# A change to a kernel

A Trainium2 kernel in raw Bass. Each change is traced through the code before it is run; then its result is given, and at the end why.

## The inputs

From the reference program:

~~~python
kernel_name = 'mk_gnn_preln_d2_gnn_r8_42a9e3'
~~~

The reference program's inputs, by name, type and shape:

~~~text
x: float32 [6250, 128]
src: int32 [106250]
dst: int32 [106250]
edge_attr_64: float32 [106250, 64]
edge_weight: float32 [106250]
L0_gnn_W: float32 [128, 128]
L0_gnn_b_lin: float32 [128]
L0_gnn_alpha: float32 [1, 4, 64]
L0_gnn_bias: float32 [128]
L1_gnn_We1: float32 [64, 128]
L1_gnn_be1: float32 [128]
L1_gnn_We2: float32 [128, 128]
L1_gnn_be2: float32 [128]
L1_gnn_Wt: float32 [1, 128]
L1_gnn_bt: float32 [128]
L1_gnn_Wn1: float32 [256, 128]
L1_gnn_bn1: float32 [128]
L1_gnn_Wn2: float32 [128, 128]
L1_gnn_bn2: float32 [128]
~~~

## The kernel

This version passes the check below. Parts that the changes do not touch are left out, as marked.

~~~python
from contextlib import ExitStack
import concourse.bass as bass
from concourse import mybir
from concourse.alu_op_type import AluOpType as ALU
P = 128
N = 6250
E = 106250
CH = 128
EC = 64
HEADS = 4
HC = CH // HEADS
SH = 2
NB = (N + P - 1) // P
NPAD = NB * P
UA = 3
UNITS_A = -(-NB // UA)
X_PARTS = [(0, 1), (1, 2), (2, 4), (4, 6), (6, 8), (8, 11), (11, 14), (14, UNITS_A)]
UB = 4
UNITS = -(-NB // UB)
TG = 4
GE = TG * P
RG = 8
HALF = RG // 2
GROUPS = -(-E // (GE * RG)) * RG
TILES = GROUPS * TG
ROUNDS = GROUPS // RG
EPAD = TILES * P
RT = RG * TG
ACCW = (N + P + P - 1) // P * P
BIG = 1.0e38
EPS = 1e-5
LCOL = 5
RW = CH + SH
FW = CH + HEADS
Q4 = P // TG
RING = 3 * RG
SPAN_SIZES = [HALF] + [RG] * (ROUNDS - 1) + [HALF]
SPANS = [(sum(SPAN_SIZES[:r]), z) for r, z in enumerate(SPAN_SIZES)]
TURNS = len(SPANS)
RAW_TURNS = 2
WCOL = 4 * SH * (RT + 2)
CARRY = WCOL + 2 * SH * (RT + 2)
# ... lines 43 to 50 stand in the diff
WORK1 = UNITS + RAW1
PROJ_SLOTS = 3
LINE_SLOTS = 3
ACT_BATCH = 16
ACT_TURNS = 4
ACT_ROUND = P // ACT_TURNS
ACT_TILES0 = [SPANS[r][0] * TG + 1 for r in range(ACT_TURNS + 2, TURNS, ACT_TURNS)]
SHORT = E // P
EMPTY = range(SHORT, TILES)
BATCH = 16
ENDS = [max(0, N - max(0, E - (g + 1) * GE)) // P if g < GROUPS - 1 else NB for g in range(GROUPS)]
FIRST_END = next(g for g in range(GROUPS) if ENDS[g] > 0)
PARTS = GROUPS - FIRST_END
CUTS = [0] + ENDS[FIRST_END:]
assert all(0 < y - x <= TG for x, y in zip(CUTS, CUTS[1:]))
LAST, CLOSE = TURNS - 1, TURNS - 2
STAGES = [0, SPANS[LAST][0] - FIRST_END, PARTS]
assert STAGES == [0, 9, 13] and SPANS[CLOSE][1] == RG
PART_SLOTS = 4
ACT_ROWS = 4
ACT_STEP = P // ACT_ROWS
ACT_TILES = [g * TG for g in range(ACT_STEP + 2, GROUPS, ACT_STEP)]
assert sum(SPAN_SIZES) == GROUPS and all(z % HALF == 0 for z in SPAN_SIZES)
def gnn_layers(nc, a, out, table1, table2, table3):
    fp32, bf16, i32 = mybir.dt.float32, mybir.dt.bfloat16, mybir.dt.int32
    ACT = mybir.ActivationFunctionType
    AX = mybir.AxisListType
    ds = bass.ds
    ctx = ExitStack()
    with ctx:
        ctx.enter_context(nc.allow_non_contiguous_dma(reason="columns of 128 numbers"))
        def sb(name, shape, dt=fp32, st=ctx):
            return st.enter_context(nc.sbuf_tensor(name, shape, dt))
        def sem(name):
            return ctx.enter_context(nc.semaphore(name))
        pair = [ctx.enter_context(nc.psum_tensor(f"pair{n}", [P, 2, 512], fp32)) for n in range(2)]
        upper = [ctx.enter_context(nc.psum_tensor(f"bank{n}", [P, 512], fp32)) for n in range(4, 8)]
        bank = [pair[n // 2][:, n % 2, :] for n in range(4)] + [b[:, :] for b in upper]
        both_sums = [pair[n][:, :, :] for n in range(2)]
        row_sums = [bank[0], bank[2]]
        stat_sums = [bank[1], bank[3]]
        x_rows = sb("x_rows", [P, NB, CH])
        feat = sb("feat", [P, NB, FW])
        logit = feat[:, :, CH:]
        acc2 = sb("acc2", [P, 2, ACCW])
        acc = acc2[:, 0, :]
        acc_w = acc2[:, 1, :]
        ident = sb("ident", [P, P])
        iota_row = sb("iota_row", [P, P])
        iota_col = sb("iota_col", [P, 1])
        iota_int = sb("iota_int", [P, P], i32)
        iota_cint = sb("iota_cint", [P, 1], i32)
        eps_col = sb("eps_col", [P, 1])
        dst_rel = sb("dst_rel", [P, TILES])
        dst_first = sb("dst_first", [1, TILES], i32)
        index = sb("index", [P, TILES], i32)
        onehot = sb("onehot", [P, 2, TG, P])
        count = sb("count", [P, NB])
        bn2_all = sb("bn2_all", [P, CH])
        wn2 = sb("wn2", [P, CH])
        x1_out = sem("x1_out")
        first_in, idx_in, dst_in, rel_done = (sem(n) for n in ("first_in", "idx_in", "dst_in", "rel_done"))
        with ExitStack() as st:
            rows0 = sb("rows0", [P, RING * TG, RW], st=st)
            spare = rows0[:, GROUPS % RING * TG:RING * TG, :].rearrange("p t c -> p (t c)")
            spare_after = GROUPS - GROUPS % RING
            sums_t, top, den = (spare[:, o * NB:(o + m) * NB].rearrange("p (b c) -> p b c", b=NB) for o, m in ((0, LCOL + SH), (8, HEADS), (12, HEADS)))
            parts = spare[:, 16 * NB:24 * NB].rearrange("p (k b c) -> p k b c", k=2, b=NB)
            part = spare[:, 24 * NB:24 * NB + PART_SLOTS * TG * CH].rearrange("p (k m c) -> p k m c", k=PART_SLOTS, c=CH)
            own_scale, sum_scale = parts[:, 1], parts[:, 0]
            rows_x = sb("rows_x", [P, LINE_SLOTS, RW], st=st)
            line_index = sb("line_index", [1, (len(LINE_TILES) + 1) * P], i32, st)
            bias_all = sb("bias_all", [P, CH], st=st)
            dst_int = sb("dst_int", [P, TILES], i32, st)
            act_index0 = dst_int[0:1, 0:len(ACT_TILES0) * P]
            first_all = sb("first_all", [P, TILES], i32, st)
            dn = sb("dn", [SH * (RT + 2) - 2, 2, P + 2], i32, st)
            line = sb("line", [SH * (RT + 2) - 2, P + 2], st=st)
            wide = [SH * (RT + 2) - 2, P]
            ends = sb("ends", wide, st=st)
            pen_f = sb("pen_f", wide, st=st)
            pen_b = sb("pen_b", wide, st=st)
            head_pen = sb("head_pen", wide, st=st)
            tail_pen = sb("tail_pen", wide, st=st)
            row_pen = sb("row_pen", [SH * (RT + 2) - 2, 2], st=st)
# ... lines 136 to 143 stand in the diff
            select = sb("select", [1, SH, P], st=st)
            select_w = sb("select_w", [1, SH, P], st=st)
            factor = sb("factor", [P, 1], st=st)
            factor_w = sb("factor_w", [P, 1], st=st)
            edge_w = sb("edge_w", [P, 2, RT, LCOL], st=st)
            sizes = sorted({z for _, z in SPANS})
            pens = {z: sb(f"pens{z}", [1, 2, SH * (z * TG + 2)], st=st) for z in sizes}
            edge_of = {z: sb(f"edge_of{z}", [1, 2, SH * (z * TG + 2)], st=st) for z in sizes}
            runs = {z: sb(f"runs{z}", [1, 2, SH * (z * TG + 2)], st=st) for z in sizes}
            lg_cols = {z: sb(f"lg_cols{z}", [P, SH * (z * TG + 2)], st=st) for z in sizes}
            normed = sb("normed", [P, 2, UA, CH], st=st)
            feats_t = sb("feats_t", [P, 2, UA * P], st=st)
            moments0 = sb("moments0", [P, WORK * UA, 6], st=st)
            mean_var0 = sb("mean_var0", [P, WORK * UA, 2], st=st)
            rows_w = moments0[:, :, :].rearrange("p m s -> p (m s)")[:, 0:2 * RW].rearrange("p (k c) -> p k c", k=2)
            std0 = sb("std0", [P, WORK * UA], st=st)
            rstd0 = sb("rstd0", [P, WORK * UA], st=st)
            shift0 = sb("shift0", [P, WORK * UA], st=st)
            w0 = sb("w0", [P, CH], st=st)
            w0_t = sb("w0_t", [P, CH], st=st)
# ... lines 164 to 170 stand in the diff
                sem(n) for n in ("w_in", "alpha_in", "blin_in", "const_set", "iota_done", "sel_done"))
            w_t, w_tc, blin_done, wa_done, wa_copied, ba_ready = (sem(n) for n in ("w_t", "w_tc", "blin_done", "wa_done", "wa_copied", "ba_ready"))
            moments_in, mean_done, std0_done, rstd_in, norm_done, normed_in, turned, copied, projected, rows_done, logits_in, table_out = (
                sem(n) for n in ("moments_in", "mean_done", "std0_done", "rstd_in", "norm_done", "normed_in", "turned", "copied", "projected", "rows_done",
                                 "logits_in", "table_out"))
            zero_done, w2_in, raw_idx_in, own_t, own_in = (sem(n) for n in ("zero_done", "w2_in", "raw_idx_in", "own_t", "own_in"))
            def starts(w):
                return min(w * UA, NB) if w < UNITS_A else (w - UNITS_A) * UA
            def size(w):
                return (NB - (UNITS_A - 1) * UA) if w == UNITS_A - 1 else UA
            def ahead(w):
                return sum(size(v) for v in range(w))
            def taken(w):
                s = slice(starts(w), starts(w) + size(w))
                return x_rows[:, s, :] if w < UNITS_A else rows0[:, s, 0:CH]
            def given(w):
                s = slice(starts(w), starts(w) + size(w))
                return feat[:, s, :] if w < UNITS_A else rows0[:, s, :]
            def width(w):
                return FW if w < UNITS_A else RW
            def kept(w):
                return slice(w * UA, w * UA + size(w))
            def product(w):
                return bank[4 + w % 3][:, 0:size(w) * width(w)].rearrange("p (m n) -> p m n", n=width(w))
            def converted(r):
                last = (SPANS[r][0] + SPANS[r][1]) * TG
                return UNITS_A + -(-last // UA)
            bias_in, biased, dn_used, set_done, sc = (
                sem(n) for n in ("bias_in", "biased", "dn_used", "set_done", "sc"))
            dn_in = [sem(f"dn_in{q}") for q in range(2)]
            (pen_ready, pen_turned, lg_kept, lg_turned, seg_ready, ends_turned, rows_ready, carry_turned, delta_ready, spread, shift_ready,
             top_ready, w_ready, w_turned, ew_ready, factor_done) = (
                sem(n) for n in ("pen_ready", "pen_turned", "lg_kept", "lg_turned", "seg_ready", "ends_turned", "rows_ready", "carry_turned",
                                 "delta_ready", "spread", "shift_ready", "top_ready", "w_ready", "w_turned", "ew_ready", "factor_done"))
            oh0, scaled0, agg0, acc0 = (sem(n) for n in ("oh0", "scaled0", "agg0", "acc0"))
            half_in = [sem(f"half_in{s}") for s in range(RING // HALF)]
            line_in = [sem(f"line_in{s}") for s in range(LINE_SLOTS)]
            line_index_in = sem("line_index_in")
            act_row_in = [sem(f"act_row_in{s}") for s in range(2)]
            act_index0_in = sem("act_index0_in")
            sw_t, b_chain, e_in, e_done, s_t, cb_ready, ca_ready, owned, own, sums_kept, parted, mixed, count_kept, tail_in = (
                sem(n) for n in ("sw_t", "b_chain", "e_in", "e_done", "s_t", "cb_ready", "ca_ready", "owned", "own", "sums_kept", "parted", "mixed",
                                 "count_kept", "tail_in"))
            def blocks_of(u):
                return slice(CUTS[u], CUTS[u + 1])
            def spread_of(u):
                return CUTS[u + 1] - CUTS[u]
            def heads(v):
                return v.rearrange("p b (h c) -> p b h c", c=HC)
            def per_head(v, u, n):
                return v[:, blocks_of(u), 0:n].unsqueeze(3).broadcast_to([P, spread_of(u), n, HC])
            def block_rows(b, u):
                return b[:, 0:spread_of(u) * P].rearrange("p (m c) -> p m c", c=CH)
            def stage(i):
                return slice(CUTS[STAGES[i]], CUTS[STAGES[i + 1]])
            def stage_of(u):
                return next(i for i in range(2) if u < STAGES[i + 1])
            turns_taken = ["t0", "t1", "t2", "t3", "t4", "t5", "t6", "t7", "t8", "s0", "s1", "s2", "s3", "t9", "t10", "t11", "t12",
                           "s4", "s5", "s6", "s7", "s8", "s9", "s10", "s11", "s12"]
            def stat_bank(u):
                return bank[6 + turns_taken.index(f"t{u}") % 2]
            def sum_bank(u):
                return bank[6 + turns_taken.index(f"s{u}") % 2]
            def tiles(r):
                return SPANS[r][1] * TG
            def pitch(r):
                return tiles(r) + 2
            def lines(r):
                return SH * pitch(r) - 2
            def groups(r):
                return range(SPANS[r][0], SPANS[r][0] + SPANS[r][1])
            def gathered_until(g):
                own = [n for n in range((g // HALF + 1) * HALF * TG) if n // TG % RING // HALF == g % RING // HALF and n not in LINE_TILES and n not in ACT_TILES0 and n not in EMPTY]
                return 16 * len(own)
            def line_total(j):
                return 16 * P * (j // LINE_SLOTS + 1)
            def row_of(n):
                if n in LINE_TILES:
                    return rows_x[:, LINE_TILES.index(n) % LINE_SLOTS, :]
                if n in ACT_TILES0:
                    return rows_w[:, ACT_TILES0.index(n) % 2, :]
                return rows0[:, n % (RING * TG), :]
            def ring_parts(r):
                n, end = SPANS[r][0] * TG, (SPANS[r][0] + SPANS[r][1]) * TG
                cuts = sorted({n, end, *(x for x in range(n, end) if x % (RING * TG) == 0), *(x + d for x in LINE_TILES + ACT_TILES0 for d in (0, 1) if n <= x + d < end)})
# ... lines 256 to 262 left out
            def first_sync(sp):
# ... lines 264 to 267 left out
                def halo(r):
                    at = sum(SH * pitch(q) for q in range(r))
                    sp.dma_start(dn[0:lines(r), r % 2, :], a["dst_halo"][at:at + lines(r), :]).then_inc(dn_in[r % 2], 16)
                regs = [sp.alloc_register(f"line{q}") for q in range(BATCH)]
                def line(j):
                    if j >= LINE_SLOTS:
                        sp.wait_ge(agg0, LINE_TILES[j - LINE_SLOTS] // TG + 1)
# ... lines 275 to 300 left out
                for j in range(len(LINE_TILES)):
                    line(j)
                sp.wait_ge(agg0, SHORT // TG - RING + 1)
                for o in range(0, E % P, BATCH):
                    fill = min(BATCH, E % P - o)
                    sp.load(regs[0:fill], line_index[0:1, len(LINE_TILES) * P + o:len(LINE_TILES) * P + o + fill])
# ... lines 307 to 313 left out
            def first_gpsimd(gp):
# ... lines 315 to 323 left out
                for n in range(RAW):
                    gp.indirect_dma_start(rows0[:, n, 0:CH], None, a["x"],
                                          bass.IndirectOffsetOnAxis(index[:, n:n + 1], 0)).then_inc(half_in[n // (TG * HALF)], 16)
                gp.wait_ge(idx_in, 16)
                gp.wait_ge(table_out, 16 * UNITS_A)
                for g in range(RAW // TG, GROUPS):
                    if g >= RING:
                        gp.wait_ge(agg0, g - RING + 1)
                    for n in range(g * TG, (g + 1) * TG):
                        if n not in LINE_TILES and n not in ACT_TILES0 and n not in EMPTY:
                            gp.indirect_dma_start(rows0[:, n % (RING * TG), :], None, table1,
                                                  bass.IndirectOffsetOnAxis(index[:, n:n + 1], 0)).then_inc(half_in[g % RING // HALF], 16)
# ... lines 336 to 339 left out
                def own_term(u):
                    gp.wait_ge(owned, u + 1)
                    gp.wait_ge(mixed, u + 1)
                    gp.tensor_tensor(x_rows[:, blocks_of(u), 0:SH * HC], x_rows[:, blocks_of(u), 0:SH * HC], feat[:, blocks_of(u), 0:SH * HC],
                                     ALU.add).then_inc(own, 1)
# ... lines 345 to 352 left out
            def first_vector(dve):
                regs = [dve.alloc_register(f"first0_{q}") for q in range(HALF * TG)]
# ... lines 355 to 370 left out
                def statistics(w):
# ... lines 372 to 374 left out
                    if w >= UNITS_A:
                        for s in range(starts(w) // (TG * HALF), (starts(w) + size(w) - 1) // (TG * HALF) + 1):
                            dve.wait_ge(half_in[s], 16 * TG * HALF)
# ... lines 378 to 388 left out
                def evacuate(w):
# ... lines 390 to 393 left out
                    dve.tensor_tensor(given(w), product(w), bias_ext[:, 0:width(w)].unsqueeze(1).broadcast_to([P, size(w), width(w)]),
                                      ALU.add).then_inc(rows_done, 1)
# ... lines 396 to 436 left out
                def scan_rows(r):
# ... lines 438 to 440 left out
                    note(dve.tensor_tensor_scan(fore[0:n, :], pen_f[0:n, :], bank[4][0:n, 0:P], -BIG, ALU.add, ALU.max))
                    settle()
                    dve.tensor_tensor_scan(seg_max[0:n, ::-1], pen_b[0:n, ::-1], fore[0:n, ::-1], -BIG, ALU.add, ALU.max).then_inc(seg_ready, 1)
                def scan_row_ends(r):
# ... lines 445 to 448 left out
                    dve.tensor_tensor_scan(runs[z][:, 0, :], pens[z][:, 0, :], edge_of[z][:, 0, :], -BIG, ALU.add, ALU.max).then_inc(rows_ready, 1)
                    dve.tensor_tensor_scan(runs[z][:, 1, ::-1], pens[z][:, 1, ::-1], edge_of[z][:, 1, ::-1], -BIG, ALU.add, ALU.max).then_inc(rows_ready, 1)
# ... lines 451 to 456 left out
                def full_maxima(r):
                    n = lines(r)
                    dve.wait_ge(carry_turned, r + 1)
                    note(dve.scalar_tensor_tensor(with_prev[0:n, :], head_pen[0:n, :], bank[5][0:n, CARRY:CARRY + 1], seg_max[0:n, :], ALU.add, ALU.max))
                    settle()
                    note(dve.scalar_tensor_tensor(top0[0:n, :], tail_pen[0:n, :], bank[5][0:n, CARRY + 1:CARRY + 2], with_prev[0:n, :], ALU.add, ALU.max))
                    settle()
                    dve.tensor_tensor(shifted[0:n, :], bank[4][0:n, 0:P], top0[0:n, :], ALU.subtract).then_inc(shift_ready, 1)
                    dve.tensor_tensor(weights[0:n, 1, :], top0[0:n, :], ends[0:n, :], ALU.mult).then_inc(top_ready, 1)
                def first_of(g):
                    dve.load(regs, dst_first[0:1, g * TG:(g + HALF) * TG])
                    return [dve.snap(v, min_val=0, max_val=N) for v in regs]
                def rescale(r, at):
                    dve.wait_ge(factor_done, 2 * (r + 1))
                    note(dve.tensor_scalar(acc[:, ds(at[0], 1)], acc[:, ds(at[0], 1)], factor[:, 0:1], None, ALU.mult))
                    note(dve.tensor_scalar(acc_w[:, ds(at[0], 1)], acc_w[:, ds(at[0], 1)], factor_w[:, 0:1], None, ALU.mult))
# ... lines 473 to 475 left out
                def add(n, v):
                    if n:
                        dve.wait_ge(acc0, n)
                    dve.tensor_tensor(acc2[:, :, ds(v, P)], acc2[:, :, ds(v, P)], both_sums[n // TG % 2][:, :, n % TG * P:(n % TG + 1) * P],
                                      ALU.add).then_inc(acc0, 1)
                def sum_group(g, at):
                    dve.wait_ge(agg0, g + 1)
                    for t in range(TG):
                        if g + 2 < GROUPS:
                            mask((g + 2) * TG + t)
                        add(g * TG + t, at[t])
# ... lines 487 to 505 left out
                at = first_of(0)
                dve.wait_ge(zero_done, 2 * ZERO_PARTS + 1)
                dve.wait_ge(own_in, UNITS_A)
                rescale(0, at)
# ... lines 510 to 514 left out
                def gather_stats(u):
                    dve.wait_ge(sw_t, u + 1)
                    dve.tensor_reduce(sums_t[:, blocks_of(u), 0:LCOL], block_rows(stat_bank(u), u).rearrange("p b (t c) -> p b c t", t=TG)[:, :, 0:LCOL, :],
                                      AX.X, ALU.add).then_inc(sums_kept, 1)
                def maxima_of(i):
                    s = stage(i)
                    dve.wait_ge(sums_kept, STAGES[i + 1])
                    link(dve.tensor_tensor(top[:, s, :], sums_t[:, s, SH + 1:], logit[:, s, :], ALU.max))
                    dve.tensor_tensor(parts[:, 0, s, :], sums_t[:, s, SH + 1:], top[:, s, :], ALU.subtract).then_inc(e_in, 1)
                    dve.tensor_tensor(parts[:, 1, s, :], logit[:, s, :], top[:, s, :], ALU.subtract).then_inc(e_in, 1)
                    dve.tensor_copy(count[:, s], sums_t[:, s, SH:SH + 1].rearrange("p b o -> p (b o)")).then_inc(count_kept, 1)
                def shares(i):
                    s = stage(i)
                    m = s.stop - s.start
                    dve.wait_ge(e_done, i + 1)
                    dve.tensor_tensor(den[:, s, 0:SH], sums_t[:, s, 0:SH], sum_scale[:, s, 0:SH], ALU.mult).then_inc(b_chain, 1)
                    link(dve.tensor_tensor(den[:, s, SH:], sums_t[:, s, SH:SH + 1].broadcast_to([P, m, SH]), sum_scale[:, s, SH:], ALU.mult))
                    linked[0] += 1
                    dve.wait_ge(b_chain, linked[0])
                    link(dve.tensor_tensor(den[:, s, :], den[:, s, :], own_scale[:, s, :], ALU.add))
                    link(dve.reciprocal(den[:, s, :], den[:, s, :]))
                    dve.tensor_tensor(own_scale[:, s, :], own_scale[:, s, :], den[:, s, :], ALU.mult).then_inc(cb_ready, 1)
                    dve.tensor_tensor(sum_scale[:, s, :], sum_scale[:, s, :], den[:, s, :], ALU.mult).then_inc(ca_ready, 1)
                def scaled_sums(u):
                    dve.wait_ge(ca_ready, stage_of(u) + 1)
                    dve.wait_ge(s_t, u + 1)
                    if u >= PART_SLOTS:
                        dve.wait_ge(mixed, u - PART_SLOTS + 1)
                    dve.tensor_tensor(heads(part[:, u % PART_SLOTS, 0:spread_of(u)]), heads(block_rows(sum_bank(u), u)), per_head(sum_scale, u, HEADS),
                                      ALU.mult).then_inc(parted, 1)
                def mix(u):
                    dve.wait_ge(parted, u + 1)
                    dve.tensor_tensor(x_rows[:, blocks_of(u), :], x_rows[:, blocks_of(u), :], part[:, u % PART_SLOTS, 0:spread_of(u)], ALU.add).then_inc(mixed, 1)
                for r in range(1, LAST):
                    span = groups(r - 1)
                    for k, g in enumerate(span):
                        if k and k % HALF == 0:
                            at = first_of(g)
                        sum_group(g, at[k % HALF * TG:(k % HALF + 1) * TG])
                        if g < NB:
                            dve.tensor_tensor(x_rows[:, g, :], x_rows[:, g, :], bias_all[:, :], ALU.add).then_inc(biased, 1)
                        if k == 0:
                            penalties(r)
                        if k == 2:
                            keep_row_penalties(r)
                    at = first_of(groups(r)[0])
                    scan_rows(r)
                    scan_row_ends(r)
                    full_maxima(r)
                    dve.wait_ge(acc0, (span[-1] + 1) * TG)
                    rescale(r, at)
                dve.wait_ge(biased, NB)
                dve.wait_ge(agg0, spare_after)
                link(dve.tensor_copy(sums_t[:, :, LCOL:], logit[:, :, SH:]))
                logits_at, ends_at, carries_at, _ = parts_after(LAST)
                for k, g in enumerate(groups(CLOSE)):
                    if k == HALF:
                        at = first_of(g)
                    sum_group(g, at[k % HALF * TG:(k % HALF + 1) * TG])
                    if k == 0:
                        penalties(LAST)
                    if k == 2:
                        keep_row_penalties(LAST)
                    if k == logits_at:
                        scan_rows(LAST)
                    if k == ends_at:
                        scan_row_ends(LAST)
                    if k == carries_at:
                        full_maxima(LAST)
                    if k >= 1:
                        gather_stats(k - 1)
                g1 = SPANS[LAST][0]
                at = first_of(g1)
                gather_stats(7)
                gather_stats(8)
                maxima_of(0)
                dve.wait_ge(acc0, g1 * TG)
                rescale(LAST, at)
                shares(0)
                sum_group(g1, at[0:TG])
                scaled_sums(0)
# ... lines 596 to 611 stand in the diff
                mix(4)
                scaled_sums(6)
                mix(5)
                scaled_sums(7)
                mix(6)
                scaled_sums(8)
                mix(7)
                scaled_sums(9)
                mix(8)
                scaled_sums(10)
                mix(9)
                scaled_sums(11)
                mix(10)
                scaled_sums(12)
                mix(11)
                mix(12)
                dve.wait_ge(count_kept, 2)
            def first_tensor(pe):
                pe.wait_ge(w_in, 16)
                pe.wait_ge(sel_done, 3)
                pe.transpose(bank[7][:, 0:P], w0[:, :], ident[:, :]).then_inc(w_t, 1)
                pe.wait_ge(w_tc, 1)
                pe.wait_ge(alpha_in, 16 * HEADS)
                pe.matmul(bank[7][:, P:P + HEADS], w0_t[:, :], alpha_bd[:, :], start=True, stop=True)
                pe.wait_ge(blin_done, 1)
                pe.matmul(bank[7][:, P + 8:P + 8 + HEADS], blin_rep[:, :], alpha_bd[:, :], start=True, stop=True).then_inc(wa_done, 1)
                def turn(w):
                    pe.wait_ge(normed_in, ahead(w + 1))
                    if w >= 2:
                        pe.wait_ge(copied, w - 1)
                    for j in range(size(w)):
                        last = pe.transpose(row_sums[w % 2][:, j * P:(j + 1) * P], normed[:, w % 2, j, :], ident[:, :])
                    last.then_inc(turned, 1)
                def project(w):
                    if w == 0:
                        pe.wait_ge(wa_copied, 2)
                    pe.wait_ge(copied, w + 1)
                    if w >= 3:
                        pe.wait_ge(rows_done, w - 2)
                    for j in range(size(w)):
                        last = pe.matmul(product(w)[:, j, :], feats_t[:, w % 2, j * P:(j + 1) * P], w0_ext[:, 0:width(w)], start=True, stop=True)
                    last.then_inc(projected, 1)
                for s in range(WORK + 1):
                    if s < WORK:
                        turn(s)
                    if s >= 1:
                        project(s - 1)
                def turn_own(w):
                    if w == 0:
                        pe.wait_ge(logits_in, UNITS_A)
                        pe.wait_ge(copied, WORK)
                    if w >= 2:
                        pe.wait_ge(own_in, w - 1)
                    for j in range(size(w)):
                        last = pe.transpose(row_sums[w % 2][:, j * P:(j + 1) * P], feat[:, starts(w) + j, 0:CH], ident[:, :])
                    last.then_inc(own_t, 1)
                for w in range(UNITS_A):
                    turn_own(w)
                pe.wait_ge(set_done, 5 + 2 * SH + 3 * len(sizes))
                def turn_penalties(r):
                    n, step = lines(r), SH * pitch(r)
                    pe.wait_ge(pen_ready, r + 1)
                    for way in range(2):
                        last = pe.transpose(bank[5][0:1, way * step:way * step + n], row_pen[0:n, way:way + 1], ident[0:n, 0:n])
                    last.then_inc(pen_turned, 1)
                def turn_logits(r):
                    n = lines(r)
                    pe.wait_ge(lg_kept, sum(len(ring_parts(q)) for q in range(r + 1)))
                    pe.transpose(bank[4][0:n, 0:P], lg_cols[SPANS[r][1]][:, 0:n], ident[:, :]).then_inc(lg_turned, 1)
                def turn_row_ends(r):
                    n, step = lines(r), SH * pitch(r)
                    pe.wait_ge(seg_ready, r + 1)
                    for way, col in enumerate((P - 1, 0)):
                        last = pe.transpose(bank[5][0:1, (2 + way) * step:(2 + way) * step + n], seg_max[0:n, col:col + 1], ident[0:n, 0:n])
                    last.then_inc(ends_turned, 1)
                def turn_carries(r):
                    n = lines(r)
                    pe.wait_ge(rows_ready, 2 * (r + 1))
                    for way in range(2):
                        last = pe.matmul(bank[5][0:n, CARRY + way:CARRY + way + 1], runs[SPANS[r][1]][:, way, 2 * way:2 * way + n], ident[0:1, 0:1], start=True, stop=True)
# ... lines 692 to 706 left out
                def sum_group(r, g):
                    k = g - SPANS[r][0]
                    if k == 0:
                        pe.wait_ge(ew_ready, 2 * (r + 1))
                    pe.wait_ge(oh0, (g + 1) * TG)
                    if g >= 2:
                        pe.wait_ge(acc0, (g - 1) * TG)
                    for t in range(TG):
                        pe.matmul(stat_sums[g % 2][t * Q4:t * Q4 + LCOL, t * P:(t + 1) * P], edge_w[:, r % 2, k * TG + t, :], onehot[:, g % 2, t, :],
                                  start=True, stop=True)
                    if k == 0:
                        spread_delta(r)
                    pe.wait_ge(scaled0, (g + 1) * TG * SH)
                    for t in range(TG):
                        last = pe.matmul(row_sums[g % 2][:, t * P:(t + 1) * P], row_of(g * TG + t)[:, 0:CH], onehot[:, g % 2, t, :], start=True, stop=True)
                    last.then_inc(agg0, 1)
# ... lines 723 to 746 left out
                for r in range(1, LAST):
                    for k, g in enumerate(groups(r - 1)):
                        sum_group(r - 1, g)
# ... lines 750 to 756 left out
                for k, g in enumerate(groups(CLOSE)):
                    sum_group(CLOSE, g)
# ... lines 759 to 772 left out
                g1 = SPANS[LAST][0]
                sum_group(LAST, g1)
                turn_sums(0)
                turn_sums(1)
                sum_group(LAST, g1 + 1)
                turn_sums(2)
                sum_group(LAST, g1 + 2)
                turn_sums(3)
                turn_stats(9)
                sum_group(LAST, g1 + 3)
# ... lines 783 to 786 left out
            def first_scalar(act):
# ... lines 788 to 800 left out
                def normalize(w):
# ... lines 802 to 804 left out
                    for j in range(size(w)):
                        at = w * UA + j
                        act.activation(normed[:, w % 2, j, :], taken(w)[:, j, :], ACT.Relu, scale=rstd0[:, at:at + 1],
                                       bias=shift0[:, at:at + 1]).then_inc(normed_in, 1)
# ... lines 809 to 820 left out
                act.activation(blin_rep[:, :], ident[:, :], ACT.Identity, bias=blin_col[:, 0:1], scale=0.0).then_inc(blin_done, 1)
# ... lines 822 to 838 left out
                def keep_logits(r):
# ... lines 840 to 843 left out
                    for g in groups(r)[::HALF]:
                        act.wait_ge(half_in[g % RING // HALF], gathered_until(g))
                    for n, end in ring_parts(r):
                        o = n - SPANS[r][0] * TG
                        into = lg_cols[SPANS[r][1]][:, :].rearrange("p (h n) -> p h n", h=SH)[:, :, o:o + end - n]
                        if n in LINE_TILES:
                            j = LINE_TILES.index(n)
# ... lines 851 to 862 left out
                def halo(r):
                    at = sum(SH * pitch(q) for q in range(r))
                    act.wait_ge(dn_used, r - 1)
                    act.dma_start(dn[0:lines(r), r % 2, :], a["dst_halo"][at:at + lines(r), :]).then_inc(dn_in[r % 2], 16)
# ... lines 867 to 886 left out
                def fetch(r):
# ... lines 888 to 893 left out
                    if k == 0 and j >= 2:
                        act.wait_ge(agg0, ACT_TILES0[j - 2] // TG + 1)
# ... lines 896 to 901 left out
                for r in range(TURNS):
# ... lines 903 to 905 left out
                    for k, g in enumerate(groups(r)):
# ... lines 907 to 913 left out
                        if k == HALF - 1 and r + 3 < TURNS:
# ... lines 915 to 921 left out
        with ExitStack() as st:
# ... lines 923 to 933 left out
            line_index1 = sb("line_index1", [1, (len(LINE_TILES1) + 1) * P], i32, st)
# ... lines 935 to 943 left out
            ea = sb("ea", [EC, 2, HALF * GE], st=st)
            ts = sb("ts", [P, 2, HALF * GE], st=st)
# ... lines 946 to 984 left out
            def line_of(g):
                return LINE_TILES1.index(g * TG) if g * TG in LINE_TILES1 else None
            def act_line_of(g):
                return ACT_TILES.index(g * TG) if g * TG in ACT_TILES else None
            def fetched(g):
                return 16 * sum(n not in LINE_TILES1 and n not in ACT_TILES and n not in EMPTY
# ... lines 991 to 993 left out
            def edges(g):
                return slice(g % HALF * GE, (g % HALF + 1) * GE)
            def second_sync(sp):
# ... lines 997 to 1006 left out
                def load(q):
                    e0 = q * HALF * GE
                    if q >= 2:
                        sp.wait_ge(h1, HALF * (q - 1))
                        sp.wait_ge(gt, HALF * (q - 1))
                    sp.dma_start(ea[:, q % 2, :], a["ea_t"][:, e0:e0 + HALF * GE]).then_inc(ea_in[q % 2], 16)
                    sp.dma_start(ts[:, q % 2, :], a["ts"][e0:e0 + HALF * GE].partition_broadcast(P)).then_inc(ts_in[q % 2], 16)
# ... lines 1014 to 1019 left out
                def tail():
                    sp.wait_ge(radd, SHORT // TG - RG1 + 1)
                    for o in range(0, E % P, BATCH):
                        fill = min(BATCH, E % P - o)
                        sp.load(regs[0:fill], line_index1[0:1, len(LINE_TILES1) * P + o:len(LINE_TILES1) * P + o + fill])
# ... lines 1025 to 1038 left out
                for j, n in enumerate(LINE_TILES1):
                    if j >= LINE_SLOTS:
                        sp.wait_ge(radd, LINE_TILES1[j - LINE_SLOTS] // TG + 1)
                    for b, o in enumerate(range(0, P, BATCH)):
                        if loaded * HALF < GROUPS and (loaded - 1) * HALF <= (j * LINE_STEP + b * LINE_STEP * BATCH // P):
# ... lines 1044 to 1046 left out
                for q in range(loaded, GROUPS // HALF):
                    if q == GROUPS // HALF - 1:
# ... lines 1049 to 1058 left out
            def second_gpsimd(gp):
                def gather(g, table):
                    for t in range(TG):
                        n = g * TG + t
                        if n not in LINE_TILES1 and n not in ACT_TILES and n not in EMPTY:
# ... lines 1064 to 1070 left out
                for g in range(RAW1, GROUPS):
# ... lines 1072 to 1074 left out
            def skewed(parts, after=None):
                for s in range(GROUPS + 3):
                    for lag, part_of in parts:
                        if 0 <= s - lag < GROUPS:
# ... lines 1079 to 1081 left out
            def second_tensor(pe):
# ... lines 1083 to 1103 left out
                def first_product(g):
                    if g % HALF == 0:
                        pe.wait_ge(ea_in[g // HALF % 2], 16 * (g // RG + 1))
                    if g >= 2:
                        pe.wait_ge(r1, g - 1)
                    pe.matmul(bank[g % 2][:, :], we1[:, :], ea[:, g // HALF % 2, edges(g)], start=True, stop=True).then_inc(h1, 1)
# ... lines 1110 to 1142 left out
                last_product(GROUPS + 3)
            def second_scalar(act):
# ... lines 1145 to 1152 left out
                def normalize(u):
# ... lines 1154 to 1156 left out
                    for j in range(members(u)):
                        at = u * UB + j
                        act.activation(normed_of(u)[:, j, :], taken1(u)[:, j, :], ACT.Relu, scale=rstd1[:, at:at + 1],
                                       bias=shift1[:, at:at + 1]).then_inc(hrelu1, 1)
# ... lines 1161 to 1184 left out
                def time_gate(g):
                    if g % HALF == 0:
                        act.wait_ge(ts_in[g // HALF % 2], 16 * (g // RG + 1))
                    if g >= 2:
                        act.wait_ge(efd, g - 1)
                    act.activation(gate[:, g % 2], ts[:, g // HALF % 2, edges(g)], ACT.Sigmoid, bias=bt[:, 0:1], scale=wt[:, 0:1]).then_inc(gt, 1)
# ... lines 1191 to 1210 left out
            def second_vector(dve):
# ... lines 1212 to 1227 left out
                def evacuate(u):
# ... lines 1229 to 1231 left out
                    dve.tensor_tensor(given1(u), psum_rows(bank[4 + u % 2], u), bn1_all[:, :].unsqueeze(1).broadcast_to([P, members(u), CH]),
                                      ALU.add).then_inc(rows1, 1)
# ... lines 1234 to 1243 left out
                regs = [dve.alloc_register(f"first1_{q}") for q in range(HALF * TG)]
# ... lines 1245 to 1251 left out
                def gated(g):
# ... lines 1253 to 1256 left out
                    dve.scalar_tensor_tensor(ef[:, g % 2], bank[2 + g % 2][:, :], be2[:, 0:1], gate[:, g % 2], ALU.add, ALU.mult).then_inc(efd, 1)
                def add_sender(g):
# ... lines 1259 to 1268 left out
                    if i is not None:
                        dve.wait_ge(act_in[i % 2], 16 * P * (i // 2 + 1))
                        dve.tensor_tensor(pre[:, g % 2, 0:1], z[:, 0:1], rows_z[:, i % 2:i % 2 + 1, :], ALU.add).then_inc(line_added, 1)
                        dve.wait_ge(line_added, sum(LINE_TILES1[q] < g * TG for q in range(len(LINE_TILES1))) + i + 1)
                        dve.tensor_tensor(pre[:, g % 2, 1:TG], z[:, 1:TG], rows[:, g % RG1, 1:TG], ALU.add).then_inc(radd, 1)
                    elif j is None:
                        dve.tensor_tensor(pre[:, g % 2], z, rows[:, g % RG1], ALU.add).then_inc(radd, 1)
                    else:
                        dve.wait_ge(line1_in[j % LINE_SLOTS], 16 * P * (j // LINE_SLOTS + 1))
                        dve.tensor_tensor(pre[:, g % 2, 0:1], z[:, 0:1], rows_y[:, j % LINE_SLOTS:j % LINE_SLOTS + 1, :], ALU.add).then_inc(line_added, 1)
                        dve.wait_ge(line_added, j + sum(n < g * TG for n in ACT_TILES) + 1)
                        dve.tensor_tensor(pre[:, g % 2, 1:TG], z[:, 1:TG], rows[:, g % RG1, 1:TG], ALU.add).then_inc(radd, 1)
                at = [None]
                def add(g):
                    if g % HALF == 0:
                        dve.load(regs, dst_first[0:1, g * TG:(g + HALF) * TG])
                        at[0] = [dve.snap(r, min_val=0, max_val=N) for r in regs]
                    dve.wait_ge(agg1, g + 1)
                    for t in range(TG):
                        v = at[0][g % HALF * TG + t]
                        if g or t:
                            dve.wait_ge(acc1, g * TG + t)
                        dve.tensor_tensor(acc[:, ds(v, P)], acc[:, ds(v, P)], bank[6 + g % 2][:, t * P:(t + 1) * P], ALU.add).then_inc(acc1, 1)
                def base(s):
                    b, k = divmod(s, HALF)
                    if b < NB and k == 0:
                        dve.tensor_tensor(x_rows[:, b, :], x_rows[:, b, :], feat[:, b, 0:CH], ALU.add).then_inc(base1, 1)
                    if b < NB and k == 2:
                        dve.wait_ge(base1, 2 * b + 1)
                        dve.scalar_tensor_tensor(x_rows[:, b, :], bn2_all[:, :], count[:, b:b + 1], x_rows[:, b, :], ALU.mult, ALU.add).then_inc(base1, 1)
                def output(s):
# ... lines 1300 to 1308 left out
                    dve.tensor_tensor(x_rows[:, closed(i), :], bank[6 + g % 2][:, 0:m * P].rearrange("p (m c) -> p m c", m=m), x_rows[:, closed(i), :],
                                      ALU.add).then_inc(o_done, 1)
                skewed(((2, masks), (1, gated), (2, add_sender), (3, add)), output)
                output(GROUPS + 3)
# ... lines 1313 to 1333 left out
def kernel(**inputs):
# ... lines 1335 to 1349 left out
    feed = {
# ... lines 1351 to 1353 left out
        "src_lines": np.ascontiguousarray(src.reshape(TILES, P)[LINE_TILES + [SHORT]]).reshape(1, -1),
        "src_lines1": np.ascontiguousarray(src.reshape(TILES, P)[LINE_TILES1 + [SHORT]]).reshape(1, -1),
# ... lines 1356 to 1378 left out
~~~

## The check

Each version is built for the chip and then run in the instruction-level simulator with its race detector on. The run must end, and the outputs must be finite and agree with the reference within bounds. A version can fail by a data race, a semaphore race, a deadlock, NaN or inf, wrong values, a read of memory that it has not written, or a refusal by the build. The simulator fills memory that was never written with NaN and refuses most reads of bytes that still belong to an earlier tile.

## Change 1, to the kernel above

~~~diff
--- before.py
+++ after.py
@@ -43,8 +43,8 @@
 RAW = sum(SPAN_SIZES[:RAW_TURNS]) * TG
 WORK = UNITS_A + RAW // UA
 ZERO_PARTS = 5
-LINE_TILES = [g * TG for g in range(28, GROUPS, 14)]
-LINE_STEP = 15
+LINE_TILES = [g * TG for g in [*range(20, GROUPS - RG - HALF, 13), GROUPS - HALF]]
+LINE_STEP = 14
 LINE_TILES1 = [g * TG for g in range(LINE_STEP + 7, GROUPS, LINE_STEP)]
 RAW1 = 8
 RG1 = 12
@@ -136,8 +136,9 @@
             same = sb("same", [1, 1], st=st)
             fore = sb("fore", wide, st=st)
             seg_max = sb("seg_max", wide, st=st)
-            with_prev = sb("with_prev", wide, st=st)
-            top0 = sb("top0", wide, st=st)
+            with_prev = fore
+            blin_rep = sb("blin_rep", [P, P], st=st)
+            top0 = blin_rep
             shifted = sb("shifted", wide, st=st)
             weights = sb("weights", [SH * (RT + 2) - 2, 2, P], st=st)
             delta = sb("delta", [1, 2, SH], st=st)
@@ -164,7 +165,6 @@
             w0_ext = sb("w0_ext", [P, FW], st=st)
             alpha_bd = sb("alpha_bd", [P, HEADS], st=st)
             blin_col = sb("blin_col", [P, 1], st=st)
-            blin_rep = sb("blin_rep", [P, P], st=st)
             bias_ext = sb("bias_ext", [P, FW], st=st)
             x_in = [sem(f"x_in{c}") for c in range(len(X_PARTS))]
             w_in, alpha_in, blin_in, const_set, iota_done, sel_done = (
@@ -596,16 +596,28 @@
                 sum_group(g1 + 1, at[TG:2 * TG])
                 scaled_sums(1)
                 mix(0)
-                sum_group(g1 + 2, at[2 * TG:3 * TG])
+                n = (g1 + 2) * TG
+                dve.wait_ge(agg0, g1 + 3)
+                add(n, at[2 * TG])
                 scaled_sums(2)
+                add(n + 1, at[2 * TG + 1])
                 mix(1)
-                sum_group(g1 + 3, at[3 * TG:4 * TG])
+                add(n + 2, at[2 * TG + 2])
                 scaled_sums(3)
-                for u in range(9, 13):
-                    gather_stats(u)
+                add(n + 3, at[2 * TG + 3])
+                mix(2)
+                n = (g1 + 3) * TG
+                dve.wait_ge(agg0, g1 + 4)
+                add(n, at[3 * TG])
+                gather_stats(9)
+                add(n + 1, at[3 * TG + 1])
+                mix(3)
+                add(n + 2, at[3 * TG + 2])
+                gather_stats(10)
+                add(n + 3, at[3 * TG + 3])
+                gather_stats(11)
+                gather_stats(12)
                 maxima_of(1)
-                mix(2)
-                mix(3)
                 scaled_sums(4)
                 shares(1)
                 scaled_sums(5)
~~~

### Trace

1. The diff, hunk by hunk.
   - Constants: `LINE_TILES` gets new members and `LINE_STEP` goes from 15 to 14, which moves `LINE_TILES1`. Touched: `line_index`, `line_index1`, `rows_x`, `rows_y`, `line_in`, `line1_in`, and every skip list.
   - Scratch: `with_prev = fore`; `blin_rep` is declared earlier; `top0 = blin_rep`.
   - The old `blin_rep` allocation is removed.
   - Vector tail: the last two `sum_group` calls are split into single `add`s, with `scaled_sums`, `mix` and `gather_stats` placed between them. Touched: `agg0`, `acc0`, `s_t`, `parted`, `mixed`, `sw_t`, `sums_kept`, banks 0–3, 6 and 7.

2. Constants by number. GROUPS = 208, TILES = 832, SHORT = 830, NB = 49, RING = 24. The new line groups are 20, 33, 46, ..., 176, 189 (14 of them) plus 204, so 15; the old list 28..196 had 13. `ACT_TILES0` has groups 44, 76, 108, 140, 172, 204 at t=1, so tile 817. The new tile 816 is the t=0 neighbour. No tile is in both lists and neither EMPTY tile (830, 831) is hit. RAW is 48 tiles and the first line tile is 80, so no raw gather is taken over.

3. Does an early line tile upset the gather counts? For g=20, half slot 5, `gathered_until` counts tiles 80..95 less tile 80, so 15·16. The Pool loop skips the same tile by the same test, so it issues 15 increments. In the last turn, `ring_parts(26)` cuts at 816, 817, 818 and 832; 817 was already a cut, so there are three parts as before. Tensor's `lg_kept` wait uses the same function. The counts agree.

4. Line slots. `line(j)` for j≥3 waits `agg0` ≥ group of line j−3 plus 1: j=3 (group 46) waits 21, j=7 (group 111) waits 73, j=14 (group 204, slot 2) waits 164. `last.then_inc(agg0, 1)` follows the t=0 matmul that reads the slot, and the Trainium skill's TensorE page says matmuls complete in program order, so the slot is free. No wait needs a group whose line is still to be issued. The tail follows with `agg0` ≥ 184; tile 830 lies in group 207, so nothing before 184 depends on it. `line_total(14)` = 16·128·5, and slot 2 gets j=2, 5, 8, 11, 14: five fills. The start of Sync's program is left out.

5. Tail index. `line_index` has (15+1)·128 entries; the tail load begins at 15·128 and takes 10. `src_lines` is `LINE_TILES + [SHORT]`, 16 rows. It fits.

6. Second layer. `LINE_TILES1` is groups 21, 35, ..., 203, 14 entries; `ACT_TILES` is 34, 66, 98, 130, 162, 194. They are disjoint, and none is below RAW1 = 8. The `line_added` targets are computed by counting both lists: at g=34 one line precedes, target 1+0+1 = 2; at g=35, j=1, target 1+1+1 = 3. Both are exact.

7. Could the interleaved `load(q)` on Sync lock against the lines? At trip j loads are issued up to (q−1)·4 ≤ 14j+12. Such a load waits `h1` ≥ 4(q−1), at most about 14j+12, which needs add_sender a few groups behind. The lines that requires, 21+14j' below that, have j' ≤ j−1 and are already issued. In the other direction, line j waits `radd` ≥ 14j−20, far below what trip j−1 loaded. At j=13, b=7 the bound is 182+12 = 194, so q reaches 49; q=50 and 51 follow in the closing loop. No cycle appears.

8. Space. Scope one drops two `wide` tensors, 2·512 B = 1024 B per partition; `line_index` grows from 14·512 to 16·512, +1024 B. Net zero. Scope two grows 512 B for `line_index1`; its total is left out.

9. `with_prev = fore`. `fore` is written by the first scan and read by the second, which increments `seg_ready`. `full_maxima` overwrites it after `carry_turned` ≥ r+1. Tensor waited `seg_ready` before the row ends, and the carries wait `rows_ready`, which follows on Vector. So the second scan has finished. The rewrite reads `seg_max`, not `fore`; `settle()` precedes the next read. The next turn's scan overwrites `fore` after the read by the `top0` instruction, which was itself noted and settled. Ordered.

10. `top0 = blin_rep`. ScalarE writes `blin_rep` (`blin_done`), Tensor reads it in the matmul that increments `wa_done`. Vector's first `top0` write waits `carry_turned`, incremented by a later matmul of the same engine; in-order completion closes it. Does anything read `blin_rep` as the bias afterwards? The printed code has only that one matmul. `[0:n]` is at most 66 partitions of 128; both names start at partition 0. All of `top0[0:n]` is written before `shifted` and `weights` read it.

11. Vector tail, group 206. g1 = 204. The removed `sum_group` also held masks, but g+2 < 208 is false for 206 and 207, so none is lost; its `agg0` wait is written out as 207 and 208. `at` has 16 entries for groups 204..207; `at[2*TG]`.. and `at[3*TG]`.. match. Each `add` still waits `acc0` ≥ n, 824 to 831, keeping overlapping windows in order.

12. Does Tensor reach each point? Its order is sum 204, s0, s1, sum 205, s2, sum 206, s3, t9, sum 207. `agg0`=207 needs s2, whose bank (turn 11) was last used by s0: `parted` ≥ 1, already issued. `scaled_sums(2)` needs s2: done. `scaled_sums(3)` comes after three adds and needs s3 (part final after group 198, bank after s1): available. `mix(2)` needs `parted` 3. `agg0`=208 needs t9 (group 204 closed, bank after s2 by `parted` 3) and `acc0` ≥ 824: all issued before.

13. Group 207 adds. `gather_stats(9)` needs `sw_t` 10: t9 precedes sum 207. `gather_stats(10)` sits after three adds; t10 closes with group 205 (`acc0` 824) and its bank followed s3 (`parted` 4, issued). `gather_stats(11)` needs group 206, 828, and t9's bank freed by `sums_kept` 10, issued. t12 needs 832, issued just before. Tensor's last turns, lines 783–786, and the bodies of `turn_stats` and `turn_sums` are left out, but `turns_taken` gives this order.

14. Bank conflicts in the new mix? Stat and sum turns alternate banks 6 and 7; adds read pair 206%2=0 and 207%2=1, while Tensor wrote pair 1 only after `acc0` ≥ 824. t9's turn waits for `scaled_sums(2)` by `parted` 3 in the old order too, so the bank waits cannot have come from the removed calls.

15. Do the late adds touch columns being transposed? ENDS gives the blocks below the smallest possible target of the next group, so the windows at or beyond `at` do not reach parts 10 or 11 when their turns start. The early `mix(2)` and `mix(3)` write blocks 2 and 3 of `x_rows` after `parted` 3 and 4; `scaled_sums(4)` waits `mixed` ≥ 1, and own_term on Pool waits `mixed`. `maxima_of(1)` still waits `sums_kept` 13. `n` is only a local integer.

16. Nothing found fails. The riskiest new access is `top0` over `blin_rep`, closed by `dve.wait_ge(carry_turned, r + 1)`; next is `gather_stats(10)` before the last add, which by `turns_taken` needs only earlier adds. The remaining doubt is in left-out turn bodies and the space of scope two. The forecast is a pass.

Verdict before the run: it passes the check (chance of passing: 86 in 100).

### Result

The version passed the check. It also gave the right result on a Trainium2 chip.

## Why change 1 passed

A near version deadlocked:

~~~text
DeadlockException: Deadlock detected!
simulate(): machine quiescent with 6 timeline(s) still parked — deadlock:
  Core 0: DVE waits for an instruction of its own.
  Core 0: DVE is stuck at I-73647 (TensorTensor, kernel.py:1292): line_added (Sem245) is 16 and must be >= 17. DVE I-74323 (TensorTensor, kernel.py:1290) would add 1, but comes 258 instructions after this wait, on the same engine; 2 more instructions would add to it.
  Core 0: PL is stuck at I-5130 (RegisterMove, just before kernel.py:1076): radd (Sem233) is 176 and must be >= 177. DVE I-73647 (TensorTensor, kernel.py:1292) would add 1, but DVE is stuck at it; 31 more instructions would add to it.
[cut]
~~~

From that version to this one:

~~~diff
--- before.py
+++ after.py
@@ -46,5 +46,5 @@
 LINE_TILES = [g * TG for g in [*range(20, GROUPS - RG - HALF, 13), GROUPS - HALF]]
 LINE_STEP = 14
-LINE_TILES1 = [g * TG for g in range(LINE_STEP + 8, GROUPS, LINE_STEP)]
+LINE_TILES1 = [g * TG for g in range(LINE_STEP + 7, GROUPS, LINE_STEP)]
 RAW1 = 8
 RG1 = 12
~~~

The place where it could most easily have broken is the two second-layer lists, which must share no group. Each `line_added` target counts both lists, but `add_sender` tests `if i is not None:` first, so a group in both lists adds one increment, not two.

In the near version `range(LINE_STEP + 8, GROUPS, LINE_STEP)` gives 22, 36, ..., 148, 162, 176, 190, 204, and `ACT_TILES` holds 34, 66, 98, 130, 162, 194. At 162 the act branch asks for 10+4+1 = 15 and gets it. At 176, j is 11 and the target is 11+5+1 = 17, but only 10+5+1 = 16 increments exist. The message prints exactly this: "is 16 and must be >= 17". Vector stops at group 176, so `radd` stays at 176, and Pool waits for 177. The remaining increments (190, 194, 204) come later on Vector itself, as the message says.

`LINE_STEP + 7` gives 21, 35, ..., 161, 175, 189, 203, disjoint from `ACT_TILES`, so every target is exact. With the earlier step of 15 the start 22 was also disjoint. The rule comes from the code and the message.

The trace in hindsight. Step 6 decided it: it lists both second-layer lists, finds them disjoint and computes exact targets. Step 16 nevertheless names `top0` over `blin_rep` as the riskiest access; the near run shows the lists were a closer risk.

Two false numbers. Step 4 says "j=3 (group 46)": group 46 is j=2; j=3 is group 59. Its wait of 21 is right. Step 15 says that `mix(2)` and `mix(3)` write blocks 2 and 3 of `x_rows`: 2 and 3 are part numbers, and with `CUTS` = 0, 2, 6, 10, 14, ... `blocks_of` gives blocks 6 to 9 and 10 to 13. Its order by `parted` 3 and 4 is right.

Steps 4, 7, 8 and 12 to 14 rest partly on left-out lines: Sync's start, the second-layer space and the `turn_stats` and `turn_sums` bodies. Step 14's closing inference about the bank waits is a guess. The pass settles the build's space and the simulated order; the chip run gave the right result.

To carry over. When the step or start of one list of specially handled groups changes, intersect it with the other list wherever semaphore targets count both but an if/else increments once per group.
